# A change to a kernel

A Trainium2 kernel in raw Bass. Each change is traced through the code before it is run; then its result is given, and at the end why.

## The inputs

The reference program's inputs, by name, type and shape:

~~~text
x: float32 [16, 64, 512]
ctx_4096: float32 [16, 64, 512]
pos_BxS2: int32 [16, 64]
mask_BxSxS2_ik0: int32 [16, 64, 64]
L0_attn_mask: int32 [512, 512]
L0_attn_weight: float32 [512, 512]
L0_attn_bias: float32 [512]
L0_xattn_Wq: float32 [512, 4096]
L0_xattn_Wk: float32 [512, 1024]
L0_xattn_Wv: float32 [512, 1024]
L0_xattn_Wo: float32 [4096, 512]
L0_ffn_A: float32 [4, 16, 512]
L0_ffn_B: float32 [4, 512, 16]
L0_ffn_Wr: float32 [4, 512]
~~~

## The kernel

This version passes the check below. Parts that the changes do not touch are left out, as marked.

~~~python
from contextlib import ExitStack
import numpy as np
import concourse.bass as bass
from concourse import mybir
F32 = mybir.dt.float32
F32R = mybir.dt.float32r
I32 = mybir.dt.int32
ALU = mybir.AluOpType
ACT = mybir.ActivationFunctionType
AX = mybir.AxisListType
P = 128
HALF = P // 2
BLK = 32
# ... lines 14 to 19 left out
EXPERTS, RANK = 4, 16
ER = EXPERTS * RANK
# ... lines 22 to 29 left out
C_END = C_TRIL + EXPERTS * EXPERTS
C_ALL = C_END + MAX_POS // P * P
def shape_constants():
# ... lines 33 to 42 left out
    c[:, C_TRIL:C_END] = np.tril(np.ones((EXPERTS, EXPERTS), np.float32), -1).reshape(1, -1)
    return c
def decoder_layer(nc, x, ctx_in, pos, smask, w_mask, w_attn, bias, wq, wk, wv, wo, lora_a, lora_b, w_router,
                  consts, out):
    B, S, E = x.shape
    TOK = B * S
    TILES = TOK // P
    CH = E // P
    UTOK = BANK
    UTILES = UTOK // P
    UB = UTOK // S
    PAIRS = KV_HEADS // 2
    PW = 2 * HEAD_DIM
    HW = GROUP * HEAD_DIM
    UNITS = TOK // UTOK
    ROWS = BANK // BLK
    assert (B, S, E, UNITS, CH, GROUP) == (16, 64, 512, 2, 4, 4)
    SCORE_SCALE = 1.0 / float(np.sqrt(HEAD_DIM))
    x_rows = x.rearrange("b s e -> (b s) e")
    ctx_rows = ctx_in.rearrange("b s e -> (b s) e")
    out_rows = out.rearrange("b s e -> (b s) e")
    pos_row = pos.rearrange("b s -> (b s)")
    k_dram = nc.dram_tensor("k_scratch", (KV_HEADS, P, TOK), F32, kind="Internal").ap()
    v_dram = nc.dram_tensor("v_scratch", (KV_HEADS, P, TILES, HEAD_DIM), F32, kind="Internal").ap()
    with ExitStack() as stack:
        def sb(name, shape, dt=F32):
            return stack.enter_context(nc.sbuf_tensor(name, shape, dt))
        def sem(name):
            return stack.enter_context(nc.semaphore(name))
        bank = [stack.enter_context(nc.psum_tensor(f"bank{i}", [P, BANK], F32)) for i in range(8)]
        QK, SC, TR, WO = bank[0:2], bank[2:4], bank[4:6], bank[6:8]
# ... lines 74 to 80 stand in the diff
        FFN_GT = RING[0:2]
        FFN_Y = [RING[2], RING[3], SC[0], SC[1], RING[0], TR[0], TR[1], RING[2]]
        with ExitStack() as shared:
            k_rot, late_f32 = (shared.enter_context(nc.sbuf_tensor(n, shape, F32)) for n, shape in (
                ("k_rot", [P, KV_HEADS, TOK]), ("late_f32", [P, 10 * BANK])))
        k_split = sb("k_split", [P, KV_HEADS, TOK], F32R)
        late = sb("late", [P, 10 * BANK], F32R)
        con = sb("con", [P, C_END])
        ident = con[:, C_IDENT:C_BLOCKS]
        xnT_hi = sb("xnT_hi", [P, CH, TOK], F32R)
        xnT_lo = sb("xnT_lo", [P, CH, TOK], F32R)
        xacc = sb("xacc", [P, TILES, E])
        cosT = sb("cosT", [P, TOK])
        sinT = sb("sinT", [P, TOK])
        cap = sb("cap", [P, B // 2, 2, BLK])
        wide_hi = sb("wide_hi", [P, CH, TOK], F32R)
        wide_lo = sb("wide_lo", [P, CH, TOK], F32R)
        ctxT_hi, ctxT_lo = wide_hi, wide_lo
        wq_hi, wo_hi = wide_hi[:, :, 0:HW], wide_hi[:, :, HW:2 * HW]
        wq_lo, wo_lo = wide_lo[:, :, 0:HW], wide_lo[:, :, HW:2 * HW]
        mid_hi = sb("mid_hi", [P, GROUP * UTOK], F32R)
        mid_lo = sb("mid_lo", [P, GROUP * UTOK], F32R)
        half = CH * PW
        wk_hi, wk_lo = (m[:, 0:half].rearrange("p (c n) -> p c n", c=CH) for m in (mid_hi, mid_lo))
        wv_hi, wv_lo = (m[:, half:2 * half].rearrange("p (c n) -> p c n", c=CH) for m in (mid_hi, mid_lo))
        oT_hi, oT_lo = (m[:, :].rearrange("p (h t) -> p h t", h=GROUP) for m in (mid_hi, mid_lo))
        raw = sb("raw", [P, TILES, E])
# ... lines 108 to 121 stand in the diff
        y_scaled, ffn_xT = ffn[:, 0:UTILES, :], ffn[:, UTILES:2 * UTILES, :]
        gated = k_rot[:, 6, 0:UTILES * ER].rearrange("p (i n) -> p i n", i=UTILES)
        rope_tmp = sb("rope_tmp", [P, 4, UTOK])
        swapped, cos_part = rope_tmp[:, 0:2, :], rope_tmp[:, 2:4, :]
        pos_f = rope_tmp[:, 0:2, :].rearrange("p a b -> p (a b)")
        pos_i = rope_tmp[:, 2:4, :].rearrange("p a b -> p (a b)").bitcast(I32)
        gm_split = xnT_hi[:, 0, 0:UTOK]
        onehot = [m[:, :, UTOK:TOK] for m in (xnT_hi, xnT_lo)]
        turned = sb("turned", [P, 2, BANK])
        pT = sb("pT", [P, 2, BANK])
        v_now = sb("v_now", [P, TILES, HEAD_DIM])
        wT_hi, wT_lo = (late[:, n * CH * E:(n + 1) * CH * E].rearrange("p (c n) -> p c n", c=CH) for n in range(2))
        table = cap[:, :, :, :].rearrange("p b i k -> p (b i k)")
        xn1T_hi, xn1T_lo = late[:, 8 * BANK:9 * BANK], late[:, 9 * BANK:10 * BANK]
        table_hi, table_lo = xn1T_hi, xn1T_lo
        b_twice, b_low_twice = late[:, 0:E], late[:, E:2 * E]
        def pair(m):
# ... lines 139 to 155 left out
        X4_F32, X5_F32 = pair(k_rot[:, 4, :]), pair(k_rot[:, 3, :])
        B12_F32 = pair(k_rot[:, 5, :])
# ... lines 158 to 160 left out
        FIRST_SUM = {n: pair(k_rot[:, n, BANK:2 * BANK]) for n in (5, 6, 7)}
        arT = sb("arT", [P, CH, ER + EXPERTS])
# ... lines 163 to 168 left out
        block_sum = sb("block_sum", [P, CH, E // SPARSE_BLOCK])
        block_on = sb("block_on", [P, CH, E // SPARSE_BLOCK])
        half_max, other_max, row_max, half_sum, other_sum, row_sum, row_inv = (
            sb(n, [P, 2, ROWS]) for n in ("half_max", "other_max", "row_max", "half_sum", "other_sum", "row_sum", "row_inv"))
        logit = sb("logit", [P, UTILES, EXPERTS])
        cmp_gt = sb("cmp_gt", [P, UTILES, EXPERTS, EXPERTS])
        cmp_eq = sb("cmp_eq", [P, UTILES, EXPERTS, EXPERTS])
        g_rank = sb("g_rank", [P, UTILES, EXPERTS])
        g_exp = sb("g_exp", [P, UTILES, EXPERTS])
        g_sel = sb("g_sel", [P, UTILES, EXPERTS])
# ... lines 179 to 181 left out
        g_scale = sb("g_scale", [P, TILES])
        f_var = sb("f_var", [P, TILES])
        f_rstd = sb("f_rstd", [P, TILES])
        a_stats = sb("a_stats", [ER + EXPERTS, 6])
        a_mean = sb("a_mean", [ER + EXPERTS, 2])
        d_ident, d_con, d_pos, d_mask, d_w, d_bias, d_cap, d_small = (sem(n) for n in (
            "d_ident", "d_con", "d_pos", "d_mask", "d_w", "d_bias", "d_cap", "d_small"))
        d_ctx = [sem(f"d_ctx{i}") for i in range(TILES)]
        d_x = [sem(f"d_x{i}") for i in range(TILES)]
# ... lines 191 to 200 left out
        qk_filled, qk_act, qk_dve = sem("qk_filled"), sem("qk_act"), sem("qk_dve")
        block_filled, block_copied = sem("block_filled"), sem("block_copied")
        v_filled, v_copied = sem("v_filled"), sem("v_copied")
        tr_filled, tr_act, tr_dve = sem("tr_filled"), sem("tr_act"), sem("tr_dve")
# ... lines 205 to 211 left out
        small_turned, small_copied = sem("small_turned"), sem("small_copied")
        b_hi_done, b_split = sem("b_hi_done"), sem("b_split")
# ... lines 214 to 216 left out
        biased = sem("biased")
        rope_sin, rotated = sem("rope_sin"), sem("rotated")
        s_turned, capped, maxed, max_moved, max_full, shift_done = (sem(n) for n in (
            "s_turned", "capped", "maxed", "max_moved", "max_full", "shift_done"))
        exp_done, summed, sum_moved, sum_full, inverted, probs_ready = (sem(n) for n in (
            "exp_done", "summed", "sum_moved", "sum_full", "inverted", "probs_ready"))
        f_mg, f_logit, f_max, f_cmp, f_centred, f_exp, f_rank, f_chosen, f_sum, f_inv, f_scale, f_gated, f_gT, f_gT_hi, f_gT_lo, f_y, f_out, f_scaled, f_added, a_step = (
            sem(n) for n in ("f_mg", "f_logit", "f_max", "f_cmp", "f_centred", "f_exp", "f_rank", "f_chosen",
                             "f_sum", "f_inv", "f_scale", "f_gated", "f_gT", "f_gT_hi", "f_gT_lo", "f_y", "f_out", "f_scaled", "f_added", "a_step"))
        TR_W = TILES
        TR_SETUP = TR_W + CH
        TR_STAGE1 = TR_SETUP + 4 * PAIRS
        QK_K = UNITS
        QK_Q = QK_K + KV_HEADS * UNITS
        ADDED_1 = TILES
# ... lines 232 to 236 left out
        def v_bank(v):
            return SC[v % 2][:, :].rearrange("p (t g d) -> p t g d", t=2, g=2)
        def late_v_stage(v):
            return raw[:, TILES - 4 + v, :]
# ... lines 241 to 244 left out
        def q_bank(u, t, h):
            if isinstance(u, int) and u == 1:
                return (*QK, *SC)[h]
# ... lines 248 to 277 left out
        def o_bank(t, r, par):
            return TR[par] if r else ring(t, par)
# ... lines 280 to 286 left out
        def row_half(par):
            return slice(par * HALF, (par + 1) * HALF)
        block = stack.enter_context(nc.Block())
        @block.sync
        def _(sp):
            def load_ctx(n):
                sp.dma_start(raw[:, n, :], ctx_rows[n * P:(n + 1) * P, :]).then_inc(d_ctx[n], 16)
# ... lines 294 to 299 left out
            def load_wo(g, part):
                heads = slice(2 * part, 2 * part + 2)
# ... lines 302 to 304 left out
            for n in range(TILES):
# ... lines 306 to 330 left out
            sp.dma_start(bias_bc, bias.unsqueeze(0).broadcast_to([P, E])).then_inc(d_bias, 16)
# ... lines 332 to 337 left out
            for n in range(4, TILES):
# ... lines 339 to 342 left out
                for i in range(2):
                    sp.dma_start(cap[quad * BLK:(quad + 1) * BLK, :, i, :].bitcast(I32),
                                 mask_blocks[quad // 2, quad % 2, i]).then_inc(d_cap, 16)
            store_v(1, 0)
            store_v(1, 1)
            def keep_k(p, done):
                sp.wait_ge(rotated, QK_K + 4 * p + 4)
                sp.dma_start(k_dram[bass.ds(2 * p, 2)].rearrange("g p k -> p g k"),
                             k_rot[:, bass.ds(2 * p, 2), :]).then_inc(done, 16)
            keep_k(0, d_kept[0])
            with sp.Fori(1, PAIRS - 1) as p:
                next_wv(p)
                store_v(p, 2)
                next_wk(p)
                store_v(p, 3)
                store_v(p + 1, 0)
                store_v(p + 1, 1)
# ... lines 360 to 371 stand in the diff
                sp.dma_start(v_dram[2 * p:2 * p + 2, :, 2 * v:2 * v + 2, :].rearrange("g p t d -> p g (t d)"),
                             late_v_stage(v).rearrange("p (g n) -> p g n", g=2)).then_inc(d_stored[v % 2], 16)
            def load_v(g, first=False):
                if not first:
                    sp.wait_ge(o_filled, 4 * g)
                sp.dma_start(v_now[:, :, :], v_dram[bass.ds(g, 1)].rearrange("o k t d -> (o k) t d")).then_inc(d_v, 16)
            for n in range(2):
                sp.wait_ge(d_stored[n], 32 * PAIRS - 16)
            load_v(0, True)
            sp.wait_ge(tr_filled, TR_STAGE1)
            load_wo(0, 0)
            keep_k(PAIRS - 1, d_kept[1])
            def move_k(g):
                sp.wait_ge(scores_ready, 4 * g)
                sp.dma_start(k_now, k_dram[bass.ds(g, 1)].rearrange("o p k -> (o p) k")).then_inc(d_k, 16)
            def stage2(g, last=False):
                if not last:
                    wait_ready(sp, 3, g + 1)
                    load_wq(g + 2)
                move_k(g + 1)
                sp.wait_ge(wo_split, GROUP * (g + 1))
                load_wo(g + 1, 0)
                load_wo(g + 1, 1)
                load_v(g + 1)
            sp.wait_ge(wq_split, CH)
            load_wq(1)
            store_late_v(2)
            store_late_v(3)
            for n in range(2):
                sp.wait_ge(d_stored[n], 32 * PAIRS)
# ... lines 402 to 407 stand in the diff
            sp.wait_ge(wo_split, GROUP)
            load_wo(1, 0)
            load_wo(1, 1)
            load_v(1)
            sp.wait_ge(wq_split, 3 * CH)
            load_wq(3)
            move_k(2)
            sp.wait_ge(wo_split, GROUP * 2)
            load_wo(2, 0)
            load_wo(2, 1)
            load_v(2)
            with sp.Fori(2, KV_HEADS - 2) as g:
                stage2(g)
            stage2(KV_HEADS - 2, last=True)
            for n in range(TILES):
                sp.wait_ge(f_added if n < UTILES else f_out, n % UTILES + 1)
                sp.dma_start(out_rows[n * P:(n + 1) * P, :], xacc[:, n, :]).then_inc(d_out, 16)
            sp.wait_ge(d_out, 16 * TILES)
        @block.tensor
        def _(pe):
# ... lines 428 to 431 left out
            def transpose_tile(dst, rows, n=CH):
                for c in range(n):
                    t = pe.transpose(dst[:, c * P:(c + 1) * P], rows[:, c * P:(c + 1) * P], ident)
                return t
            def project_v(p, v, tiles=(0, 1), first=False):
                if 0 in tiles and (not isinstance(p, int) or 4 * p + v >= 2):
                    pe.wait_ge(v_copied, 4 * p + v - 1)
                for j in tiles:
                    tile = 2 * v + j
                    tok = slice(tile * P, (tile + 1) * P)
                    for c in range(CH):
                        if first and j == 0:
                            pe.wait_ge(wv0_split, c + 1)
                        m = mm3(SC[v % 2][:, j * PW:(j + 1) * PW], (ctxT_hi[:, c, tok], ctxT_lo[:, c, tok]),
# ... lines 446 to 449 left out
            def transpose_ctx(n):
                pe.wait_ge(d_ctx[n], 16)
                if n >= 6:
                    pe.wait_ge(tr_dve, n - 5)
                transpose_tile(CTX_T[n], raw[:, n, :]).then_inc(tr_filled, 1)
# ... lines 455 to 461 left out
            for n in range(TILES):
                transpose_ctx(n)
            pe.wait_ge(tr_dve, TILES)
            project_v(0, 0, first=True)
            project_v(0, 1)
            project_v(0, 2)
            pe.wait_ge(table_split, 1)
            rope_table(0)
            rope_table(1)
            pe.wait_ge(blocks_reduced, 1)
            pe.matmul(WO[0][:, 0:CH * (E // SPARSE_BLOCK)], con[:, C_BLOCKS:C_IOTA],
                      block_sum[:, :, :].rearrange("p c b -> p (c b)"), start=True, stop=True).then_inc(block_filled, 1)
            def transpose_w(c):
                pe.wait_ge(w_masked, 1)
                for r in range(CH):
                    m = pe.transpose(W_T[c][:, r * P:(r + 1) * P], w_rows[:, r, c * P:(c + 1) * P], ident)
                m.then_inc(tr_filled, 1)
# ... lines 479 to 485 stand in the diff
                m.then_inc(small_turned, 1)
                for c in range(CH):
                    m = pe.transpose(SMALL_T[1][0:ER, c * P:(c + 1) * P], b_rows[:, c, :], ident)
                m.then_inc(small_turned, 1)
            def project_k_tile(p, h, t, by_head=False):
                n, b = (2 * t + h, h) if by_head else (2 * h + t, t)
                pe.wait_ge(qk_dve, QK_K + 4 * p + n - 1)
                tok = slice(t * UTOK, (t + 1) * UTOK)
                col = slice(h * HEAD_DIM, (h + 1) * HEAD_DIM)
                for c in range(CH):
                    m = mm3(QK[b][:, :], (wk_hi[:, c, col], wk_lo[:, c, col]),
                            (ctxT_hi[:, c, tok], ctxT_lo[:, c, tok]), c == 0, c == CH - 1)
                m.then_inc(qk_filled, 1)
            def project_k(p, h):
                for t in range(UNITS):
                    project_k_tile(p, h, t)
            def project_k0(n):
                project_k_tile(0, n // 2, n % 2)
            def transpose_norm(p, second):
                for j in range(2):
                    k = 4 * p + 2 * second + j
                    pe.wait_ge(ln_out, 2 * (norm2_index(p) if second else norm1_index(p)) + j + 1)
                    pe.wait_ge(tr_dve, TR_W + j + 1 if isinstance(k, int) and k < 2 else TR_SETUP + k - 1)
                    transpose_tile(TR[j], (norm2 if second else norm1)[:, j, :]).then_inc(tr_filled, 1)
            def linear(p, j):
                pe.wait_ge(tr_dve, TR_SETUP + 4 * p + j + 1)
                hi, lo = xn1T_hi, xn1T_lo
                for c in range(CH):
                    cols = slice(c * P, (c + 1) * P)
# ... lines 515 to 555 left out
            def late_v(v):
                pe.wait_ge(shift_done, v - 1)
                for j in range(2):
                    tok = slice((2 * v + j) * P, (2 * v + j + 1) * P)
                    for c in range(CH):
                        m = mm3(TR[v % 2][:, j * PW:(j + 1) * PW], (ctxT_hi[:, c, tok], ctxT_lo[:, c, tok]),
                                (wv_hi[:, c, :], wv_lo[:, c, :]), c == 0, c == CH - 1)
                m.then_inc(v_filled, 1)
            def project_q(u, t, h, new_wq=None):
                tok = slice(t * UTOK, (t + 1) * UTOK)
                col = slice(h * HEAD_DIM, (h + 1) * HEAD_DIM)
# ... lines 567 to 579 left out
            def second_q(h):
                if h < 2:
                    pe.wait_ge(qk_dve, QK_Q + h + 1)
                else:
                    pe.wait_ge(s_turned, h - 1)
                project_q(1, 1, h)
            def scores(u, t):
                if not isinstance(u, int) or u > 0:
                    pe.wait_ge(s_turned, 2 * u)
                pe.wait_ge(rotated, QK_Q + GROUP * u + GROUP)
                for bp in range(UB // 2):
                    for par in range(2):
                        batch = 2 * bp + par
                        m = pe.matmul(SC[bp // 2][row_half(par), (bp % 2) * 256:(bp % 2 + 1) * 256],
# ... lines 594 to 597 left out
            def times_v(g, u, t, tiles_out=2):
# ... lines 599 to 601 left out
                for r in range(2):
# ... lines 603 to 605 left out
                    for i in range(2):
                        for par in range(2):
                            cols = slice(i * 256, (i + 1) * 256)
                            m = pe.matmul(o_bank(t, r, par)[:, cols], v_now[row_half(par), t * UTILES + 2 * r + i, :],
                                          pT[row_half(par), r, cols], start=True, stop=True)
                    m.then_inc(o_filled, 1)
            def project_out(u, i, dst):
                w_hi, w_lo = (wq_hi, wq_lo) if isinstance(u, int) and u >= LAST - 1 else (wo_hi, wo_lo)
                pe.wait_ge(o_lo, 4 * u + 2 * (i // 2) + 2)
                tok = slice(i * P, (i + 1) * P)
                for h in range(GROUP):
                    m = mm3(dst[:, :], (oT_hi[:, h, tok], oT_lo[:, h, tok]),
                            (w_hi[:, h, :], w_lo[:, h, :]), h == 0, h == GROUP - 1)
                m.then_inc(wo_filled, 1)
            def output_tile(g, u, t, i):
                pe.wait_ge(wo_split, GROUP * (g + 1))
                if not isinstance(u, int) or u < LAST - 1:
                    pe.wait_ge(qk_dve, QK_Q + GROUP * (u + 2) + i + 1)
                project_out(u, i, ring(1 - t, i))
            def unit(u, t, g_out, new_wq=None, first=False):
                scores(u, t)
# ... lines 627 to 632 stand in the diff
                if h < 2:
                    pe.wait_ge(qk_dve, QK_Q - 1 + h)
                else:
                    pe.wait_ge(x_added, ADDED_1 - 3 + h)
# ... lines 637 to 643 stand in the diff
                second_q(h)
            late_v(2)
            late_v(3)
            def multiply(i, j, dst, first=True, last=True):
                (w_hi, w_lo), (x_hi, x_lo) = W_OF[i], X_OF[i]
                col = slice(j * P, (j + 1) * P)
                for c in range(2):
                    m = mm3(dst[:, :], (w_hi[:, c, col], w_lo[:, c, col]), (x_hi[:, c, :], x_lo[:, c, :]),
                            first and c == 0, last and c == 1, goes_on=not (first and last))
                m.then_inc(FILLED[i][0], 1)
            def weights_of(i, g):
                wait_ready(pe, i, g)
                if i in X_PLACE:
                    pe.wait_ge(x_ready, X_PLACE[i])
            def m2(u, g):
                weights_of(2, g)
                for j in range(2):
                    pe.wait_ge(s_turned, 2 * u + j + 1)
                    multiply(2, j, SC[j])
# ... lines 663 to 687 left out
            def even_unit(g, last=False):
# ... lines 689 to 702 left out
                    pe.wait_ge(t1_added, t1_count(5, g + 1, j))
                    multiply(3, j, RING[j], first=False)
                if not last:
                    m2(u, g + 2)
                if last:
                    for i in range(UTILES):
                        if i >= 2:
                            pe.wait_ge(s_turned, 2 * u + i - 1)
                        project_out(u - 1, i, (*RING[2:4], *SC)[i])
                    return
                pe.wait_ge(t1_added, t1_count(3, g + 1, 0))
                project_out(u - 1, 0, RING[0])
                for j in range(2):
                    pe.wait_ge(c11_added, fast_count(g + 2, j))
                    project_out(u - 1, 1 + j, SC[j])
                pe.wait_ge(t1_added, t1_count(3, g + 1, 1))
                project_out(u - 1, 3, RING[1])
# ... lines 720 to 725 stand in the diff
            times_v(1, 3, 1)
            for h in range(GROUP):
                next_q(4, 0, h)
            output_tile(1, 3, 1, 0)
            output_tile(1, 3, 1, 1)
            weights_of(1, FIRST_FAST)
            for j in range(2):
                pe.wait_ge(qk_dve, QK_Q + GROUP * 5 + 3 + j)
                multiply(1, j, RING[2 + j], last=False)
            m2(4, FIRST_FAST)
            for i in range(2, UTILES):
                pe.wait_ge(x_added, ADDED_1 + UTILES * 3 + i - 1)
                project_out(3, i, RING[i - 2])
            with pe.Fori(2, KV_HEADS - 2) as g:
                odd_unit(g)
                pe.wait_ge(d_k, 16 * (g + 1))
                even_unit(g)
# ... lines 743 to 745 left out
            def ffn_transpose(*tiles):
                for n in tiles:
                    if n < 2:
                        pe.wait_ge(s_turned, 2 * LAST + 2)
# ... lines 750 to 753 left out
            def ffn_down(*tiles):
                for n in tiles:
# ... lines 756 to 759 left out
                    for c in range(CH):
                        m = pe.matmul(FFN_MG[n // UTILES][:, j * P:j * P + ER + EXPERTS],
                                      ffn_xT[:, j, c * P:(c + 1) * P], arT[:, c, :], start=(c == 0), stop=(c == CH - 1))
                    m.then_inc(f_mg, 1)
            def ffn_turn(t):
                pe.wait_ge(f_gated, t + 1)
                pe.wait_ge(x_added, ADDED_1 + UTILES * LAST + t + 1)
                for j in range(UTILES):
                    m = pe.transpose(FFN_GT[t][0:ER, j * P:(j + 1) * P], gated[:, j, :], ident)
                m.then_inc(f_gT, 1)
            def ffn_up(*tiles):
                for n in tiles:
                    pe.wait_ge(b_split, 2)
# ... lines 773 to 775 left out
                    if n == TILES - 1:
                        pe.wait_ge(f_scaled, 1)
                    j = n % UTILES
                    cols = slice(j * P, (j + 1) * P)
                    pe.matmul(FFN_Y[n][:, :], gm_split[:, cols], b_twice, start=True, stop=False)
                    pe.matmul(FFN_Y[n][:, :], gm_split[:, cols], b_low_twice, start=False, stop=True).then_inc(f_y, 1)
# ... lines 782 to 808 left out
        def _(act):
# ... lines 810 to 831 left out
            def cosines(t):
                act.wait_ge(qk_filled, t + 1)
                tok = slice(t * UTOK, (t + 1) * UTOK)
                copy(cosT[0:HALF, tok], QK[t][0:HALF, :])
                copy(cosT[HALF:P, tok], QK[t][0:HALF, :]).then_inc(qk_act, 1)
            for n in range(TILES):
# ... lines 838 to 851 left out
            copy(block_on[:, :, :].rearrange("p c b -> p (c b)"), WO[0][:, 0:CH * (E // SPARSE_BLOCK)]).then_inc(block_copied, 1)
# ... lines 853 to 856 left out
            def small_weights():
                act.wait_ge(small_turned, 1)
                copy(arT[:, :, :], bank_chunks(SMALL_T[0])[:, :, 0:ER + EXPERTS]).then_inc(small_copied, 1)
                act.wait_ge(small_turned, 2)
                copy(b_twice[0:ER, :], SMALL_T[1][0:ER, :])
                copy(b_twice[ER:P, :], SMALL_T[1][0:ER, :]).then_inc(b_hi_done, 1)
            def first_norm_hi(p, j):
                act.wait_ge(tr_filled, TR_SETUP + 4 * p + j + 1)
                if j:
                    act.wait_ge(wo_filled, 2 * p + 1)
                copy(xn1T_hi, TR[j][:, :]).then_inc(tr_act, 1)
# ... lines 868 to 871 left out
            def second_norm_hi(p):
                for j in range(2):
                    act.wait_ge(tr_filled, TR_SETUP + 4 * p + 2 + j + 1)
                    copy(tok_tile(xnT_hi, 2 * p + j), bank_chunks(TR[j])).then_inc(tr_act, 1)
# ... lines 876 to 878 left out
            def late_copy_v(v):
                act.wait_ge(v_filled, 4 * (PAIRS - 1) + v + 1)
                copy(late_v_stage(v).rearrange("p (g t d) -> p t g d", t=2, g=2),
                     TR[v % 2][:, :].rearrange("p (t g d) -> p t g d", t=2, g=2)).then_inc(v_copied, 1)
# ... lines 883 to 922 left out
            def round_wo(g):
                act.wait_ge(wo_filled, TILES * (g + 1))
# ... lines 925 to 930 left out
            def shift_halves(dst, src, j):
                part = slice(0, 2) if j is None else slice(j, j + 1)
# ... lines 933 to 945 left out
                    act.activation(turned[:, j, :], turned[:, j, :], ACT.Exp, scale=SCORE_SCALE).then_inc(exp_done, 1)
            def output_hi(u, t):
                for r in range(2):
                    act.wait_ge(o_filled, 2 * u + r + 1)
                    for par in range(2):
                        copy(o_view(oT_hi, r, par), o_rows(o_bank(t, r, par))).then_inc(o_hi, 1)
            def unit(u, t):
                swap_q(u + 1, 1 - t, 0)
                move_max(u)
                swap_q(u + 1, 1 - t, 1)
                exponentials(u)
                if u == 4:
                    round_weight(7, FIRST_FAST)
                    round_weight(6, FIRST_FAST)
                move_sum(u)
                swap_q(u + 1, 1 - t, 2)
                if u == 4:
# ... lines 963 to 968 stand in the diff
            swap_q(0, 0, 0)
            swap_q(0, 0, 1)
# ... lines 971 to 977 stand in the diff
            move_max(0, 1)
            exponentials(0, 0)
            swap_q(1, 1, 2)
            exponentials(0, 1)
            move_sum(0, 0)
            swap_q(1, 1, 3)
            move_sum(0, 1)
            late_copy_v(2)
            late_copy_v(3)
            def round_weight(i, g):
                if i in (1, 2, 4):
                    act.wait_ge(d_wq, 16 * g + 16)
                else:
                    wait_summed(act, i, g)
                if not is_first(g):
                    wait_filled(act, i, g - 1, 1)
                elif i in (1, 2, 4, 5):
# ... lines 995 to 1023 left out
            def round_wo_head(g, h):
                if h == 0:
                    act.wait_ge(wo_filled, TILES * (g + 1))
# ... lines 1027 to 1107 left out
            def ffn_gT_hi(t):
# ... lines 1109 to 1111 left out
                copy(gm_split[0:ER, :], FFN_GT[t][0:ER, :]).then_inc(f_gT_hi, 1)
# ... lines 1113 to 1134 left out
        def _(dve):
# ... lines 1136 to 1143 left out
            def lo_part(dst_lo, value, hi):
                return tt(dst_lo, value, hi.bitcast(F32), ALU.subtract)
            def carry_wait():
                dve.memset(tick[:, :], 0.0)
            def layernorm_stats(n, m, rows):
                carry_wait()
                for j in range(m):
                    dve.bn_stats(stats[:, j, :], rows(j)).then_inc(ln_stats, 1)
                dve.wait_ge(ln_stats, n + m)
                carry_wait()
                for j in range(m):
                    dve.bn_aggr(mean_var[:, j, :], stats[:, j, :]).then_inc(ln_aggr, 1)
# ... lines 1156 to 1158 left out
            def layernorm_apply(n, m, rows, dst):
                for j in range(m):
                    dve.wait_ge(ln_rstd, n + j + 1)
                    dve.tensor_scalar(dst(j), rows(j), mean_var[:, j, 0:1], rstd[:, j, :],
                                      ALU.subtract, ALU.mult).then_inc(ln_out, 1)
            def layernorm_pair(pair, rows, dst):
                layernorm_stats(2 * pair, 2, rows)
                layernorm_apply(2 * pair, 2, rows, dst)
# ... lines 1167 to 1174 left out
            def ctx_lo(n):
                dve.wait_ge(tr_act, n + 1)
                lo_part(tok_tile(ctxT_lo, n), bank_chunks(CTX_T[n]), tok_tile(ctxT_hi, n)).then_inc(tr_dve, 1)
            dve.memset(minus_half[:, :], -0.5).then_inc(const_set, 1)
            for n in range(TILES):
                ctx_lo(n)
            for c in range(CH):
                dve.wait_ge(wv0_hi_done, c + 1)
                lo_part(wv_lo[:, c, :], wv_raw[:, c, :], wv_hi[:, c, :]).then_inc(wv0_split, 1)
# ... lines 1184 to 1199 left out
            lo_part(table_lo, table, table_hi).then_inc(table_split, 1)
# ... lines 1201 to 1203 left out
            def sines(t):
                dve.wait_ge(qk_act, t + 1)
                tok = slice(t * UTOK, (t + 1) * UTOK)
# ... lines 1207 to 1215 left out
            def weight_lo(c):
                dve.wait_ge(tr_act, TR_W + c + 1)
                lo_part(wT_lo[:, c, :], W_T[c][:, :], wT_hi[:, c, :]).then_inc(tr_dve, 1)
            def rope(use, src, dst, t):
                b = use_parity(use)
                n = use[0] + use[1] - QK_K
                tok = slice(t * UTOK, (t + 1) * UTOK)
# ... lines 1223 to 1228 left out
            def rope_k(p, h, t, by_head=False):
                n, b = (2 * t + h, h) if by_head else (2 * h + t, t)
                dst = k_rot[:, bass.ds(2 * p + h, 1), t * UTOK:(t + 1) * UTOK].rearrange("p o k -> p (o k)")
                rope((QK_K + 4 * p, n), QK[b], by_batch(dst), t)
            def first_norm_lo(p, j):
                dve.wait_ge(tr_act, TR_SETUP + 4 * p + j + 1)
                lo_part(xn1T_lo, TR[j][:, :], xn1T_hi).then_inc(tr_dve, 1)
            def second_norm_lo(p):
                for j in range(2):
                    dve.wait_ge(tr_act, TR_SETUP + 4 * p + 2 + j + 1)
                    lo_part(tok_tile(xnT_lo, 2 * p + j), bank_chunks(TR[j]), tok_tile(xnT_hi, 2 * p + j)).then_inc(tr_dve, 1)
            def add_linear(p, j):
                rows = x_rows_of(p)(j)
                dve.wait_ge(biased, 2 * p + j + 1)
                dve.wait_ge(wo_filled, 2 * p + j + 1)
                tt(rows, rows, WO[j][:, :], ALU.add).then_inc(x_added, 1)
# ... lines 1245 to 1262 left out
            dve.wait_ge(tr_filled, TR_SETUP + 2)
# ... lines 1264 to 1270 left out
            for n in range(4, TILES):
                dve.wait_ge(d_x[n], 16)
            with dve.Fori(1, PAIRS - 1) as p:
                first_norm_lo(p, 0)
                dve.wait_ge(tr_filled, TR_SETUP + 4 * p + 2)
# ... lines 1276 to 1279 left out
                second_norm_stats(p)
                rope_k(p, 0, 0)
                second_norm_apply(p)
                rope_k(p, 0, 1)
                rope_k(p, 1, 0)
                second_norm_lo(p)
                rope_k(p, 1, 1)
            first_norm_lo(PAIRS - 1, 0)
            dve.wait_ge(d_cap, 16 * 2 * (P // BLK))
            dve.tensor_scalar(cap[:, :, :, :], cap[:, :, :, :].bitcast(I32), 0.0, NO_CAP, ALU.not_equal, ALU.mult).then_inc(cap_step, 1)
            dve.wait_ge(cap_step, 1)
            dve.tensor_scalar(cap[:, :, :, :], cap[:, :, :, :], MASK_FILL, None, ALU.add).then_inc(cap_step, 1)
            rope_k(PAIRS - 1, 0, 0, by_head=True)
            rope_k(PAIRS - 1, 1, 0, by_head=True)
            first_norm_lo(PAIRS - 1, 1)
            add_linear(PAIRS - 1, 0)
            rope_k(PAIRS - 1, 0, 1, by_head=True)
            rope_k(PAIRS - 1, 1, 1, by_head=True)
# ... lines 1298 to 1309 stand in the diff
                return a.unsqueeze(2).broadcast_to([P, ROWS, BLK])
            def turn_scores(u, j):
                if not isinstance(u, int) or u > 0:
# ... lines 1313 to 1320 stand in the diff
                dve.wait_ge(s_turned, 2 * u + j + 1)
                n = t * UTILES + 2 * j
                a = TR[j][:, :].rearrange("p (n h k) -> p n h k", n=2, h=GROUP)
                tt(a, a, cap[:, n:n + 2, :, :].rearrange("p n i k -> p n (i k)").unsqueeze(2)
                   .broadcast_to([P, 2, GROUP, S]), ALU.min).then_inc(capped, 1)
            def find_max(u, j):
                dve.wait_ge(capped, 2 * u + j + 1)
                dve.tensor_reduce(half_max[:, j, :], by_block(TR[j][:, :]), AX.X, ALU.max).then_inc(maxed, 1)
            def join_max(u, j=None):
                part, done, n = (slice(0, 2), 2, 2) if j is None else (slice(j, j + 1), j + 1, 1)
                dve.wait_ge(maxed, 2 * u + done)
                dve.wait_ge(max_moved, 2 * u + done)
                tt(row_max[:, part, :], half_max[:, part, :], other_max[:, part, :], ALU.max).then_inc(max_full, n)
            def shift(u, j):
                dve.wait_ge(max_full, 2 * u + j + 1)
                tt(by_block(turned[:, j, :]), by_block(TR[j][:, :]), spread(row_max[:, j, :]),
                   ALU.subtract).then_inc(shift_done, 1)
# ... lines 1338 to 1340 left out
            def join_sum(u, j=None):
                part, done, n = (slice(0, 2), 2, 2) if j is None else (slice(j, j + 1), j + 1, 1)
# ... lines 1343 to 1354 left out
            def output_lo(u, t, *halves):
                for r in halves or range(2):
                    for par in range(2):
                        dve.wait_ge(o_hi, 4 * u + 2 * r + par + 1)
                        lo_part(o_view(oT_lo, r, par), o_rows(o_bank(t, r, par)), o_view(oT_hi, r, par)).then_inc(o_lo, 1)
# ... lines 1360 to 1372 left out
            def add_output(u, t, i, src):
                dve.wait_ge(wo_filled, TILES + UTILES * u + i + 1)
                rows = xacc[:, t * UTILES + i, :]
                tt(rows, rows, src[:, :], ALU.add).then_inc(x_added, 1)
# ... lines 1377 to 1403 left out
            def add_c11(g, j):
                add_kept(2, g, j, SC[j], q_rot[0][:, :, j, :], (m1_kept, fast_count(g, j)), c11_added)
# ... lines 1406 to 1448 left out
            def even_unit(g, last=False):
# ... lines 1450 to 1480 left out
                if last:
                    turn_probs(u, 0)
                    turn_probs(u, 1)
                    for i in range(UTILES):
                        add_output(u - 1, 1, i, (*RING[2:4], *SC)[i])
                    return
                add_output(u - 1, 1, 0, RING[0])
                add_output(u - 1, 1, 1, SC[0])
                add_output(u - 1, 1, 2, SC[1])
# ... lines 1490 to 1492 left out
            def unit(u, t):
# ... lines 1494 to 1498 left out
                for j in range(2):
                    find_max(u, j)
                q_cos(u + 1, 1 - t, 0)
                join_max(u)
                shift(u, 0)
                shift(u, 1)
                q_cos(u + 1, 1 - t, 1)
                find_sum(u, 0)
                find_sum(u, 1)
                q_add(u + 1, 0)
                q_cos(u + 1, 1 - t, 2)
                join_sum(u)
                q_add(u + 1, 1)
                q_add(u + 1, 2)
                q_cos(u + 1, 1 - t, 3)
                add_output(u - 1, 1 - t, 0, ring(t, 0))
                q_add(u + 1, 3)
# ... lines 1516 to 1521 stand in the diff
                last_two = RING[0:2] if u == 4 else (ring(t, 2), ring(t, 3))
                add_output(u - 1, 1 - t, 2, last_two[0])
                add_output(u - 1, 1 - t, 3, last_two[1])
            for n in range(2):
                dve.wait_ge(d_stored[n], 32 * PAIRS - 16)
            dve.wait_ge(cap_step, 2)
            for h in range(GROUP):
                if h == 2:
# ... lines 1530 to 1538 stand in the diff
            unit(3, 1)
            unit(4, 0)
            with dve.Fori(2, KV_HEADS - 2) as g:
                odd_unit(g)
                even_unit(g)
            odd_unit(KV_HEADS - 2)
            even_unit(KV_HEADS - 2, last=True)
            def ffn_stats(*tiles):
                done = 4 * PAIRS + tiles[-1] + 1
                carry_wait()
                for j, n in enumerate(tiles):
                    dve.bn_stats(stats[:, j, :], xacc[:, n, :]).then_inc(ln_stats, 1)
                dve.wait_ge(ln_stats, done)
                carry_wait()
                for j in range(len(tiles)):
                    dve.bn_aggr(mean_var[:, j, :], stats[:, j, :]).then_inc(ln_aggr, 1)
                dve.wait_ge(ln_aggr, done)
                for j, n in enumerate(tiles):
                    dve.tensor_scalar(f_var[:, n:n + 1], mean_var[:, j, 1:2], EPS, None, ALU.add).then_inc(ln_var, 1)
            def ffn_gates(t):
                inner = FFN_MG[t][:, :].rearrange("p (i n) -> p i n", i=UTILES)
                def grid(a, axis):
                    return a.unsqueeze(axis).broadcast_to([P, UTILES, EXPERTS, EXPERTS])
# ... lines 1562 to 1566 left out
                tt(logits, inner[:, :, ER:ER + EXPERTS], rstds.unsqueeze(2).broadcast_to([P, UTILES, EXPERTS]),
# ... lines 1568 to 1572 left out
                tt(centred, logits, g_max[:, :].unsqueeze(2).broadcast_to([P, UTILES, EXPERTS]),
                   ALU.subtract).then_inc(f_centred, 1)
                tt(above, grid(logits, 2), grid(logits, 3), ALU.is_gt)
                dve.wait_ge(f_cmp, 3 * t + 1)
                tt(equal, equal, con[:, C_TRIL:C_END].rearrange("p (e f) -> p e f", e=EXPERTS).unsqueeze(1)
                   .broadcast_to([P, UTILES, EXPERTS, EXPERTS]), ALU.mult).then_inc(f_cmp, 1)
# ... lines 1579 to 1589 left out
                tt(gated.rearrange("p i (e r) -> p i e r", e=EXPERTS),
                   inner[:, :, 0:ER].rearrange("p i (e r) -> p i e r", e=EXPERTS),
                   chosen.unsqueeze(3).broadcast_to([P, UTILES, EXPERTS, RANK]), ALU.mult).then_inc(f_gated, 1)
# ... lines 1593 to 1598 left out
            def ffn_gT_lo(t):
                dve.wait_ge(f_gT_hi, t + 1)
                for i in range(2):
                    cols = slice(i * 2 * P, (i + 1) * 2 * P)
                    lo_part(gm_split[ER:P, cols], FFN_GT[t][0:ER, cols], gm_split[0:ER, cols]).then_inc(f_gT_lo, 1)
# ... lines 1604 to 1649 left out
            for n in range(UTILES, TILES):
                ffn_result(n)
        @block.gpsimd
        def _(pool):
            def lo_part(dst_lo, value, hi):
                return pool.tensor_tensor(dst_lo, value, hi.bitcast(F32), ALU.subtract)
# ... lines 1656 to 1661 left out
            def split_wk(p):
                pool.wait_ge(wk_hi_done, p + 1)
                lo_part(wk_lo, wk_raw, wk_hi).then_inc(wk_split, 1)
            def add_bias(p):
                for j in range(2):
                    pool.wait_ge(ln_out, 2 * norm1_index(p) + j + 1)
                    rows = xacc[:, bass.ds(2 * p + j, 1), :].rearrange("p o e -> p (o e)")
                    pool.tensor_tensor(rows, rows, bias_bc, ALU.add).then_inc(biased, 1)
            def split_wv(p):
                pool.wait_ge(wv_hi_done, p)
                lo_part(wv_lo, wv_raw, wv_hi).then_inc(wv_split, 1)
# ... lines 1673 to 1677 left out
            pool.tensor_tensor(w_blocks, w_blocks, block_sum[:, :, :].rearrange("p c b -> p (c b)").unsqueeze(2)
                               .broadcast_to([P, CH * (E // SPARSE_BLOCK), SPARSE_BLOCK]), ALU.mult).then_inc(w_masked, 1)
# ... lines 1680 to 1693 left out
            def split_wq(g):
                for c in range(CH):
                    pool.wait_ge(wq_hi_done, CH * g + c + 1)
                    lo_part(wq_lo[:, c, :], wq_raw[:, c, :], wq_hi[:, c, :]).then_inc(wq_split, 1)
            def split_wo(g):
                for h in range(GROUP):
                    pool.wait_ge(wo_hi_done, GROUP * g + h + 1)
                    lo_part(wo_lo[:, h, :], wo_raw[:, h, :], wo_hi[:, h, :]).then_inc(wo_split, 1)
# ... lines 1702 to 1706 left out
            def normalise(u, j):
                pool.wait_ge(inverted, 2 * u + j + 1)
                rows = turned[:, j, :].rearrange("p (n k) -> p n k", k=BLK)
                pool.tensor_tensor(rows, rows, row_inv[:, j, :].unsqueeze(2).broadcast_to([P, ROWS, BLK]),
# ... lines 1711 to 1716 left out
            def sum_first_weights():
# ... lines 1718 to 1721 left out
                pool.tensor_tensor(s3, A11_RAW, A21_RAW, ALU.subtract).then_inc(w_summed, 1)
                sum_w(5, g, A21_RAW, A22_RAW, ALU.add)
                wait_summed(pool, 7, g)
                pool.tensor_tensor(s2, A22_RAW, s3, ALU.subtract).then_inc(w_summed, 1)
                wait_summed(pool, 6, g)
                pool.tensor_tensor(s4, A12_RAW, s2, ALU.subtract).then_inc(w_summed, 1)
# ... lines 1728 to 1730 left out
            def split_x(i, value):
                pool.wait_ge(x_rounded, X_PLACE[i])
                lo_part(X_OF[i][1], value, X_OF[i][0]).then_inc(x_ready, 1)
            def sum_weights(g):
                wait_ready(pool, 4, g)
                sum_w(7, g, A11_RAW, A21_RAW, ALU.subtract)
                sum_w(5, g, A21_RAW, A22_RAW, ALU.add)
                wait_summed(pool, 5, g)
                sum_w(6, g, A22_RAW, A11_RAW, ALU.subtract)
                wait_summed(pool, 6, g)
                sum_w(3, g, A12_RAW, A22_RAW, ALU.subtract)
            def split_weight(i, g):
                wait_rounded(pool, i, g)
                lo_part(W_OF[i][1], weight_sum(i, g), W_OF[i][0]).then_inc(w_ready, 1)
# ... lines 1745 to 1788 left out
            pool.wait_ge(tr_dve, TR_SETUP + 4 * PAIRS)
            pool.wait_ge(wo_filled, TILES)
# ... lines 1791 to 1796 left out
            pool.tensor_tensor(X7_F32, X7_F32, B12_F32, ALU.subtract).then_inc(x_summed, 1)
# ... lines 1798 to 1805 left out
            sum_x(3, X5_F32, B12_F32, B11_F32, ALU.subtract)
# ... lines 1807 to 1809 left out
            sum_x(4, X4_F32, B21_F32, X6_F32, ALU.subtract)
# ... lines 1811 to 1837 left out
            for h in range(GROUP):
                pool.wait_ge(wo_hi_done, GROUP * (KV_HEADS - 1) + h + 1)
                lo_part(wq_lo[:, h, :], wo_raw[:, h, :], wq_hi[:, h, :]).then_inc(wo_split, 1)
            for n in range(TILES):
# ... lines 1842 to 1863 left out
~~~

## The check

Each version is built for the chip and then run in the instruction-level simulator with its race detector on. The run must end, and the outputs must be finite and agree with the reference within bounds. A version can fail by a data race, a semaphore race, a deadlock, NaN or inf, wrong values, a read of memory that it has not written, or a refusal by the build. The simulator fills memory that was never written with NaN and refuses most reads of bytes that still belong to an earlier tile.

## Change 1, to the kernel above

~~~diff
--- before.py
+++ after.py
@@ -74,7 +74,8 @@
         RING = [*WO, *QK]
         CTX_T = [*TR, *QK, *WO, *TR]
         W_T = [*TR, *WO]
-        SMALL_T = TR
+        SMALL_T = SC
+        SMALL_UNIT = 2
         LAST_OUT = RING
         FFN_X = SC
         FFN_MG = TR
@@ -108,14 +109,14 @@
         wq_raw, wo_raw = raw[:, 0:CH, :], raw[:, CH:2 * CH, :]
         norm1, norm2 = raw[:, 0:2, :], raw[:, CH:CH + 2, :]
         bias_bc = raw[:, CH + 2, :]
-        b_rows = raw[:, CH + 2, 0:CH * ER].rearrange("p (c r) -> p c r", c=CH)
-        ar_rows = raw[0:ER + EXPERTS, CH + 3, :]
         q_mem = sb("q_mem", [P, GROUP * UTOK])
         wk_raw = q_mem[:, 0:CH * PW].rearrange("p (c n) -> p c n", c=CH)
         wv_raw = q_mem[:, CH * PW:2 * CH * PW].rearrange("p (c n) -> p c n", c=CH)
         w_rows = k_rot[:, 4:6, :].rearrange("p a (b n) -> p (a b) n", n=E)
         m_rows = k_rot[:, 6:8, :].rearrange("p a (b n) -> p (a b) n", n=E)
         k_now = k_rot[:, 0, :]
+        b_rows = k_rot[:, 6, 0:CH * ER].rearrange("p (c r) -> p c r", c=CH)
+        ar_rows = k_rot[0:ER + EXPERTS, 7, 0:E]
         q_rot = (q_mem[:, :].rearrange("p (b h q) -> p b h q", b=UB, h=GROUP),
                  k_rot[:, 1:3, :].rearrange("p a (b h q) -> p (a b) h q", h=GROUP, q=S))
         ffn = k_rot[:, 1:5, :].rearrange("p a (b n) -> p (a b) n", n=E)
@@ -360,12 +361,6 @@
                 keep_k(p, d_kept[0])
             sp.wait_ge(tr_filled, TR_SETUP + 4 * (PAIRS - 1) + 2)
             load_wq(0)
-            sp.wait_ge(biased, TILES)
-            sp.dma_start(ar_rows[0:ER, :], lora_a.rearrange("e r k -> (e r) k")).then_inc(d_small, 16)
-            sp.dma_start(ar_rows[ER:ER + EXPERTS, :], w_router).then_inc(d_small, 16)
-            for c in range(CH):
-                sp.dma_start(b_rows[:, c, :].rearrange("p (e r) -> p e r", e=EXPERTS),
-                             lora_b[:, c * P:(c + 1) * P, :].rearrange("e p r -> p e r")).then_inc(d_small, 16)
             def store_late_v(v):
                 p = PAIRS - 1
                 sp.wait_ge(v_copied, 4 * p + v + 1)
@@ -402,6 +397,11 @@
             load_wo(0, 1)
             for n in range(2):
                 sp.wait_ge(d_kept[n], (48, 16)[n])
+            sp.dma_start(ar_rows[0:ER, :], lora_a.rearrange("e r k -> (e r) k")).then_inc(d_small, 16)
+            sp.dma_start(ar_rows[ER:ER + EXPERTS, :], w_router).then_inc(d_small, 16)
+            for c in range(CH):
+                sp.dma_start(b_rows[:, c, :].rearrange("p (e r) -> p e r", e=EXPERTS),
+                             lora_b[:, c * P:(c + 1) * P, :].rearrange("e p r -> p e r")).then_inc(d_small, 16)
             move_k(1)
             sp.wait_ge(wq_split, 2 * CH)
             load_wq(2)
@@ -479,7 +479,7 @@
             def transpose_small():
                 pe.wait_ge(a_step, 3)
                 pe.wait_ge(d_small, 16 * (2 + CH))
-                pe.wait_ge(tr_dve, TR_SETUP + 4 * PAIRS)
+                pe.wait_ge(s_turned, 2 * SMALL_UNIT + 2)
                 for c in range(CH):
                     m = pe.transpose(SMALL_T[0][:, c * P:c * P + ER + EXPERTS], ar_rows[:, c * P:(c + 1) * P],
                                      con[0:ER + EXPERTS, 0:ER + EXPERTS])
@@ -627,6 +627,8 @@
                 times_v(g_out, u - 1, 1 - t, tiles_out=0 if first else 2)
                 for h in range(GROUP):
                     next_q(u, t, h, new_wq)
+                if u == SMALL_UNIT:
+                    transpose_small()
                 for i in range(UTILES):
                     output_tile(g_out, u - 1, 1 - t, i)
             for h in range(GROUP):
@@ -637,7 +639,6 @@
                 if h == 2:
                     transpose_norm(PAIRS - 1, 1)
                 project_q(0, 0, h, new_wq=0)
-            transpose_small()
             second_q(0)
             scores(0, 0)
             for h in range(1, GROUP):
@@ -720,6 +721,8 @@
             unit(1, 1, 0, new_wq=CH, first=True)
             pe.wait_ge(d_k, 16)
             unit(2, 0, 0)
+            pe.wait_ge(small_copied, 1)
+            pe.wait_ge(b_split, 2)
             unit(3, 1, 1, new_wq=2 * CH)
             pe.wait_ge(d_k, 32)
             scores(4, 0)
@@ -963,6 +966,8 @@
                     round_weight(1, FIRST_FAST)
                     round_weight(2, FIRST_FAST)
                 swap_q(u + 1, 1 - t, 3)
+                if u == SMALL_UNIT:
+                    small_weights()
             round_wq(0)
             swap_halves((QK_K + 4 * (PAIRS - 1), 2), QK[0])
             swap_halves((QK_K + 4 * (PAIRS - 1), 3), QK[1])
@@ -971,7 +976,6 @@
             second_norm_hi(PAIRS - 1)
             swap_q(0, 0, 2)
             swap_q(0, 0, 3)
-            small_weights()
             swap_q(1, 1, 0)
             move_max(0, 0)
             swap_q(1, 1, 1)
@@ -1298,12 +1302,13 @@
             add_linear(PAIRS - 1, 1)
             second_norm_stats(PAIRS - 1)
             second_norm_apply(PAIRS - 1)
-            dve.wait_ge(d_small, 16 * (2 + CH))
-            dve.bn_stats(a_stats[:, :], ar_rows).then_inc(a_step, 1)
-            dve.wait_ge(a_step, 1)
-            dve.bn_aggr(a_mean[:, :], a_stats[:, :]).then_inc(a_step, 1)
-            dve.wait_ge(a_step, 2)
-            dve.tensor_scalar(ar_rows, ar_rows, a_mean[:, 0:1], None, ALU.subtract).then_inc(a_step, 1)
+            def centre_small():
+                dve.wait_ge(d_small, 16 * (2 + CH))
+                dve.bn_stats(a_stats[:, :], ar_rows).then_inc(a_step, 1)
+                dve.wait_ge(a_step, 1)
+                dve.bn_aggr(a_mean[:, :], a_stats[:, :]).then_inc(a_step, 1)
+                dve.wait_ge(a_step, 2)
+                dve.tensor_scalar(ar_rows, ar_rows, a_mean[:, 0:1], None, ALU.subtract).then_inc(a_step, 1)
             def by_block(a):
                 return a.rearrange("p (n k) -> p n k", k=BLK)
             def spread(a):
@@ -1313,8 +1318,6 @@
                     dve.wait_ge(o_lo, 4 * u)
                 else:
                     dve.wait_ge(tr_dve, TR_SETUP + 4 * PAIRS)
-                    dve.wait_ge(small_copied, 1)
-                    dve.wait_ge(b_split, 2)
                 dve.wait_ge(scores_ready, 2 * u + j + 1)
                 dve.transpose(TR[j][:, :], SC[j][:, :]).then_inc(s_turned, 1)
             def cap_scores(u, t, j):
@@ -1516,6 +1519,12 @@
                 add_output(u - 1, 1 - t, 1, ring(t, 1))
                 turn_probs(u, 0)
                 turn_probs(u, 1)
+                if u == SMALL_UNIT - 1:
+                    centre_small()
+                if u == SMALL_UNIT:
+                    dve.wait_ge(b_hi_done, 1)
+                    for rows in (slice(0, ER), slice(ER, P)):
+                        lo_part(b_low_twice[rows, :], SMALL_T[1][0:ER, :], b_twice[0:ER, :]).then_inc(b_split, 1)
                 if u == 4:
                     add_c11(FIRST_FAST, 0)
                     add_c11(FIRST_FAST, 1)
@@ -1530,9 +1539,6 @@
                     second_norm_lo(PAIRS - 1)
                 q_cos(0, 0, h)
                 q_add(0, h)
-            dve.wait_ge(b_hi_done, 1)
-            for rows in (slice(0, ER), slice(ER, P)):
-                lo_part(b_low_twice[rows, :], SMALL_T[1][0:ER, :], b_twice[0:ER, :]).then_inc(b_split, 1)
             first_unit()
             unit(1, 1)
             unit(2, 0)
~~~

### Trace

1. The hunks, in order.
 - Banks: `SMALL_T` goes from TR (banks 4, 5) to SC (banks 2, 3). `SMALL_UNIT = 2` is new.
 - SBUF: `b_rows` goes from raw row 6 to `k_rot[:, 6, 0:256]`. `ar_rows` goes from raw row 7 to `k_rot[0:68, 7, 0:512]`.
 - SP, first hunk: six small loads and the wait `biased >= TILES` leave.
 - SP, second hunk: the six loads return after the `d_kept` waits.
 - PE: `transpose_small` waits on `s_turned >= 6` instead of `tr_dve`. It is called in unit 2 after the `next_q` loop, and the early call goes. Waits on `small_copied` and `b_split` come before unit 3.
 - ACT: `small_weights()` moves to the end of unit 2.
 - DVE: the centring becomes `centre_small()` at the end of unit 1. `turn_scores(0)` loses two waits. The two `b_low_twice` subtractions move to unit 2.

2. Shapes. CH*ER = 4*64 = 256 and E = 512, both inside TOK = 1024. `k_rot` is F32, as raw is, so the DMA dtypes, `bn_stats` and the transposes keep their types. `ar_rows` starts at partition 0 with 68 partitions. No SBUF or PSUM is added. `b_rows` is defined after `k_rot` and before its uses.

3. Do the loads overwrite K before it is saved? Rows 6 and 7 are pair 3. `keep_k(PAIRS - 1, d_kept[1])` waits for `rotated` at QK_K + 16, reads both rows, and adds 16 to `d_kept[1]`. Pairs 0, 1 and 2 add 48 to `d_kept[0]`. The loads follow waits for (48, 16). The Trainium skill says that a full completion count means the data landed, so the copy has read its source. Head 0's scores use `k_now`, row 0. The save is safe.

4. Who else touches rows 6 and 7 while the small data lives there, from these loads to PE's transposes in unit 2? `w_rows` is rows 4 and 5. `m_rows` is rows 6 and 7, but it is older than the rotated K that replaced it. `q_rot[1]` is rows 1 and 2, and `ffn` is rows 1 to 4. `gated` uses row 6, columns 0 to 255, only in the FFN. `X4_F32`, `X5_F32` and `B12_F32` are rows 4, 3 and 5. `FIRST_SUM` takes rows 5, 6 and 7 at columns 512 to 1023, while the new data ends at 256 and 512, so they are disjoint. The places of X6, X7, B11 and B21, and the uses of `k_split`, which shares `k_rot`'s bytes, are left out. The printed lines show no collision. If rounded weights use the first halves, ACT's printed `round_weight(7, FIRST_FAST)` and `round_weight(6, FIRST_FAST)` come in unit 4, behind ACT's own `small_turned` wait. This remains the main uncertainty.

5. Did the removed `biased >= 8` wait protect `bias_bc`, raw row 6? The next writer is `late_copy_v(2)`, which waits for `v_filled` 15. PE issues `late_v(2)` after `transpose_norm(PAIRS - 1, 1)`, which waits on the last `ln_out`. DVE issues that norm after `add_linear(PAIRS - 1, 1)`, which waits for `biased` at 2*3+1+1 = 8. The chain still orders the bias reads first. `load_wo(0, 1)` comes after both late stores and the `d_stored` waits. Nothing relied on the removed line alone.

6. Is TR still protected in unit 0? `turn_scores(0, j)` keeps `tr_dve >= TR_SETUP + 16`, so the last norm reads are done. The small weights no longer use TR, so the two dropped waits had nothing left to guard there. Kept in place they would have blocked unit 0, since their producers now come in unit 2.

7. SC in unit 2. `scores(2, 0)` fills SC[0:2], and DVE turns them to `s_turned` 5 and 6. PE's new wait is 2*2+2 = 6, so both reads have finished before the transposes write. Unit 1's queries use `(*QK, *SC)`, but `scores(1, 1)` must already have replaced and consumed them. Output tiles use the ring. The body of `q_bank` for other units is left out. The printed fast products into SC begin at unit 4.

8. SC after the transposes. ACT waits for `small_turned` 1 and reads SC[0] while PE writes SC[1], a different bank. ACT waits for 2 before reading SC[1]. DVE waits for `b_hi_done`, which sits on ACT's second copy from SC[1]. ACT is strict FIFO by the Trainium skill, so the earlier copy that fills `b_twice[0:ER]` precedes it. ACT and DVE thus do not share the bank at one time. PE waits for `small_copied >= 1` and `b_split >= 2` before unit 3, and the second DVE subtraction brings `b_split` to 2. No bank conflict appears.

9. The centring. SP's six DMAs bring `d_small` to 96, and both DVE and PE wait for 16*(2+4) = 96. Sharing one semaphore is harmless, since only the full total is awaited. `a_step` goes 1, 2, 3: `bn_aggr` waits for 1, `tensor_scalar` for 2, PE for 3. `u == SMALL_UNIT - 1` is met once, by `unit(1, 1)`; unit 0 is `first_unit`. The later `odd_unit` and `even_unit` are separate bodies.

10. Can DVE hang in unit 1 on `d_small`? SP must pass `wq_split` CH, the late V stores, `d_stored` and `d_kept`. The late copies come at the end of ACT's unit 0, fed by PE's `late_v` and DVE's `shift_done` of unit 0. All are earlier than DVE's unit 1 tail. The loads stand before `move_k(1)`, which waits for `scores_ready >= 4`, so no later score is needed.

11. Can unit 2 form a cycle? PE needs `a_step` 3 from DVE unit 1 and `s_turned` 6 from the start of DVE unit 2, and then issues the transposes. It proceeds to the four output tiles, whose `qk_dve` waits reach QK_Q + 4*3 + 4 = QK_Q + 16. The matching `q_cos(3, 1, 3)` stands on DVE before the new `b_hi_done` wait. DVE's `add_output` for tiles 0 and 1 needs output tiles PE issues without waiting for `b_split`. ACT reaches `small_weights` after `swap_q(3, 1, 3)`, fed by the `next_q` loop before the transposes. PE then waits for `b_split` 2 before unit 3, and DVE supplies it before any wait for unit 3's scores. No edge points back.

12. The later destination write. `b_twice` and `b_low_twice` are `late[:, 0:2E]`, once part of `wT_hi`. The linear layer has finished with it. The earlier code already held the result there from unit 0, so the longer free interval adds no competitor in the printed lines. `arT` has its own tensor. FFN readers are after unit 3: PE has waited for `small_copied`, and `ffn_up` also waits for `b_split` 2. `ident` and the tril constants in `con` have no printed writer in between.

13. Weighing. The riskiest access is the six DMAs into `k_rot` rows 6 and 7. The K save is closed by the `d_kept` waits, and `FIRST_SUM` by its column offset BANK. An unseen x-sum temporary in those rows would be a data race, and it is the leading alternative. The waits, counts, bank order and lifetimes that are printed all close, so the forecast is a pass.

Verdict before the run: it passes the check (chance of passing: 76 in 100).

### Result

The version failed with a data race.

~~~text
RaceCondition: Single-core race (core 0)
READ(xnT_hi) without proper synchronization with prior op WRITE(xnT_hi) which is Activation instruction #98, but this READ is only synchronized with Activation instructions through #95.
Prior Instruction I-2892 : ACT Activation wait:S[tr_filled]>=27 out=[dt.float32r@xnT_hi_set+768:[[4096, 128], [1024, 4], [1, 128]]] in=[dt.float32@bank4_set:[[512, 128], [1, 512]], 0, 1, 0] func=ActivationFunctionType.Copy  update:S[tr_act]++1
Current Instruction I-1045 :  PE Matmult wait:S[qk_dve]>=19 out=[dt.float32@bank0_set:[[512, 128], [1, 512]]] in=[dt.float32r@xnT_hi_set+512:[[4096, 128], [1, 512]], dt.float32r@wide_hi_set:[[4096, 128], [1, 128]]] start_tensor_calc=True stop_tensor_calc=False tile_size=(128, 128) tile_position=(0, 0) 
  F
~~~

## Trying a fix

The prior write, waiting for `tr_filled` 27 = 12+12+3, is `second_norm_hi(PAIRS - 1)` with j = 0: tile 6 of `xnT_hi`, hence +768. The current read, waiting for `qk_dve` 19 = QK_Q+1, is `second_q(0)`, whose tokens from +512 include tiles 6 and 7. PE is ordered only through ACT #95. The message is cut after that instruction. Change 1 removed the early `transpose_small()`, whose `tr_dve >= TR_SETUP + 4 * PAIRS` also protected these queries. `project_q(0, 0, h)` reads only the first half, and the first query's `qk_dve` increment can precede `second_norm_lo`. A repair must wait for 28, covering both last tiles, `xnT_lo` and, through DVE's `tr_act` waits, `xnT_hi`. Placing it just before `second_q(0)` restores the dependency without the small transposes and covers the later second-half queries.

~~~diff
--- before.py
+++ after.py
@@ -640,4 +640,5 @@
                     transpose_norm(PAIRS - 1, 1)
                 project_q(0, 0, h, new_wq=0)
+            pe.wait_ge(tr_dve, TR_SETUP + 4 * PAIRS)
             second_q(0)
             scores(0, 0)
~~~

The count 28 is reached by `second_norm_lo(PAIRS - 1)`, whose PE transposes are already issued; DVE needs no second-half query before it. The original code held this same wait at this place, so it should add no deadlock. The remaining risk is a second race hidden by this one: left-out x-sum operands, likely B11 or B21, may occupy `k_rot` rows 6 or 7 while the small data is there. That keeps the forecast near even. Chance of passing: 54 in 100.

The patched version passed the check.

The pass confirms that the restored wait closes the reported race and that the two last low parts need no later score. It gives up none of the moved loads, banks or calls, and keeps only the order that the kernel had at this point before the change. The forecast's worry over B11 or B21 was a guess at left-out lines, and no race appeared there. The patched version was not run on a chip.

## Why change 1 failed

The deciding rule comes from the message and the code: a read of what another engine wrote needs a chain of waits, or a draining barrier, that covers the producer of every operand. Before the change, the `tr_dve` wait inside the early `transpose_small()` gave PE that chain, since PE issues in program order. A chip could be harmed too: the Trainium skill's architecture page calls unsynchronised access by independent engines a real hazard.

The trace in hindsight. Step 1 recorded the replaced `tr_dve` wait and the removed early call, but no step asked which writes the neighbour left behind, `second_q(0)`, reads; step 7 looked at unit 1's queries for their banks alone. Step 6 checked only `turn_scores(0, j)` and the TR banks. Its claim that "the last norm reads are done" holds for DVE's transpose into TR, not for PE's earlier query product. Step 7 examined the new `s_turned` wait for SC without asking what the old wait had ordered besides the banks. Step 13 then declared that the printed waits all close, which is false for the operands of `second_q(0)`, and ranked an x-sum temporary in `k_rot` as the leading danger. The patched version passed with the six small loads still in those rows.

The printed code was enough to raise the doubt: `project_q(1, 1, h)`, the wait `QK_Q + h + 1`, and DVE's `if h == 2:` placing `second_norm_lo` after `q_cos(0, 0, 0)` and `q_add(0, 0)`. PE's last `transpose_norm` wait on `tr_dve` reaches only 12+15-1 = 26. The bodies of the two DVE helpers and most of `project_q` are left out, so the message settles that no other wait covers the read. `scores(0, 0)` waits for `rotated` QK_Q + 4. Likely the last of that count comes from `q_add(0, 3)`, later than the low parts, which would leave `second_q(0)` as the exposed call.

To carry over. When a block that contains a semaphore wait moves later on an in-order engine, recheck each instruction that used to follow it and now comes before it: list its operands' producers and confirm that a remaining chain of waits and queue order covers each one, beyond the moved block's own buffers.
